# A change to a kernel

A Trainium2 kernel in Tile for eight cores. Each change is traced through the code before it is run; then its result is given, and at the end why.

## The inputs

From the reference program:

~~~python
kernel_name = 'mk_vit_tower_cls_d1_tok_img1024_r4_1e375f'
~~~

The reference program's inputs, by name, type and shape, before any split over the cores:

~~~text
x: bfloat16 [8, 512, 256, 4]
cls_tok: bfloat16 [1, 1, 256]
L0_tok_weight: bfloat16 [256, 4]
L0_tok_weighted_sum: bfloat16 [256, 256]
L0_attn_w_qkv: bfloat16 [768, 256]
L0_attn_b_qkv: bfloat16 [768]
L0_attn_w_out: bfloat16 [256, 256]
L0_attn_b_out: bfloat16 [256]
L0_ffn_W_router: bfloat16 [256, 8]
L0_ffn_W_gate: bfloat16 [8, 256, 512]
L0_ffn_b_gate: bfloat16 [8, 512]
L0_ffn_W_up: bfloat16 [8, 256, 512]
L0_ffn_b_up: bfloat16 [8, 512]
L0_ffn_W_out: bfloat16 [8, 512, 256]
L0_ffn_b_out: bfloat16 [8, 256]
~~~

## The kernel

This version passes the check below. Parts that the changes do not touch are left out, as marked.

~~~python
import numpy as np
import ml_dtypes
import concourse.bass as bass
from concourse import mybir
from concourse.libnrt import PhysicalAddress, logical_to_physical_core_id
from concourse.replica_groups import get_dma_mask_from_physical
BF = mybir.dt.bfloat16
F16 = mybir.dt.float16
U16 = mybir.dt.uint16
F32 = mybir.dt.float32
U32 = mybir.dt.uint32
I32 = mybir.dt.int32
ACT = mybir.ActivationFunctionType
OP = mybir.AluOpType
AX = mybir.AxisListType
NTOK = 513
NP = 528
NQ = 544
NG = 65
TT = 88
E = 8
HALVES = [(0, 257), (257, 271)]
NEWTON = 2
PIECES = [(0, 2), (2, 2), (4, 1), (5, 1)]
def input_shard_spec():
    return {"x": (("core_a", "core_b", "hbm"), None, None, None)}
def _consts():
    q = np.arange(128)
    ident = np.eye(128)
    blk = (q[:, None] // 16 == np.arange(8)[None, :]).astype(np.float64)
# ... lines 31 to 38 left out
def _consts16():
    q = np.arange(128)
    rep2 = 2.0 * (q[:, None] % 16 == q[None, :] % 16)
    itok = np.tile(1 + np.arange(NP)[None, :], (128, 1))
    tok = 1 + q[:, None] + TT * np.arange(6)[None, :]
    return np.concatenate([rep2, itok, tok], 1).astype(np.float16)
def kernel(tc, ins, outs):
# ... lines 46 to 52 left out
    with (
        tc.tile_pool(name="sb", bufs=1) as sb,
        tc.tile_pool(name="wk", bufs=2) as wk,
        tc.tile_pool(name="ps", bufs=4, space=bass.MemoryType.PSUM) as ps,
    ):
        def pst(name, tag="m"):
            return ps.tile([128, 512], F32, name=name, tag=tag, bufs=4 if tag == "m" else 2)
        def psb(name, tag="m"):
            return ps.tile([128, 1024], BF, name=name, tag=tag, bufs=4 if tag == "m" else 2)
# ... lines 62 to 88 left out
def _compute(tc, nc, ins, cnp, cdram, cnp16, cdram16, sb, wk, pst, psb, mine):
    pe, dve, act, pool = nc.tensor, nc.vector, nc.scalar, nc.gpsimd
    if True:
# ... lines 92 to 104 left out
        blk = cst[:, 128:136]
# ... lines 106 to 131 left out
        bout = sb.tile([8, 256], BF, name="bout")
# ... lines 133 to 135 left out
        wf = sb.tile([128, E, 4, 256], BF, name="wf")
        c16 = sb.tile([128, cnp16.shape[1]], F16, name="c16")
        nc.sync.dma_start(out=c16[:], in_=cdram16[:, :])
        rep2 = c16[:, 0:128]
        itok = c16[:, 128:128 + NP]
# ... lines 141 to 150 left out
        for _ in range(8):
            pe.matmul(wps[:, :], lhsT=warm[:, 0:128], rhs=warm[:, :], start=True, stop=True, skip_group_check=True)
# ... lines 153 to 172 left out
        o9 = sb.tile([TT, 9], I32, name="o9")
        h1b, hlo, sq2 = [], [], []
        for pi, (t0, nt) in enumerate(PIECES):
            cn = nt * TT
            for nm, lst in (("h1b", h1b), ("hlo", hlo), ("sqb", sq2)):
                lst.append(sb.tile([128, 2, cn + 40], BF, name=f"{nm}{pi}"))
        def pads():
            pool.memset(hnp[:, 0:1, :], 0.0)
            pool.memset(o9[:], 0)
            for pi, (t0, nt) in enumerate(PIECES):
                for lst in (h1b, hlo, sq2):
# ... lines 184 to 187 left out
        for d in range(4):
            dve.tensor_scalar(out=dg[:, 0, d, :], in0=ident, scalar1=wdf[:, 0, d:d + 1], scalar2=None, op0=OP.mult)
            act.mul(dg[:, 1, d, :], ident, wdf[:, 1, d:d + 1])
        wemb = sb.tile([128, 2, 4, 256], BF, name="wemb", tag="wemb")
        for oc in range(2):
            for ic in range(2):
                p = pst("wembp")
                pe.matmul(p[:, :], lhsT=ws[:, oc, ic * 128:(ic + 1) * 128], rhs=dg[:, oc].rearrange("p d o -> p (d o)"), start=True, stop=True)
                eng = act.copy if ic == 0 else dve.tensor_copy
                eng(out=wemb[:, ic, :, oc * 128:(oc + 1) * 128], in_=p[:, :].rearrange("p (d o) -> p d o", d=4))
        h32 = sb.tile([128, 2, NP], F32, name="h32")
        h16 = sb.tile([128, 2, NP], BF, name="h16")
        for t in range(4):
            p = psb("xtp")
# ... lines 202 to 206 left out
            eng = act.copy if t % 2 == 1 else dve.tensor_copy
            eng(out=xT[:, :, 1 + t * 128:1 + (t + 1) * 128], in_=p[:, :].rearrange("p (k n) -> p k n", k=8))
        def embed(c0, cn, oc):
            p = pst("hp")
            for k in range(8):
                pe.matmul(p[:, 0:cn], lhsT=wemb[:, k // 4, k % 4, oc * 128:(oc + 1) * 128], rhs=xT[:, k, c0:c0 + cn],
                          start=(k == 0), stop=(k == 7 and c0 > 0), skip_group_check=True)
            if c0 == 0:
                pe.matmul(p[:, 0:1], lhsT=clsr[0:1, oc * 128:(oc + 1) * 128], rhs=onerow[:, 0:1], start=False, stop=True, skip_group_check=True)
            act.copy(out=h16[:, oc, c0:c0 + cn], in_=p[:, 0:cn])
            dve.tensor_copy(out=h32[:, oc, c0:c0 + cn], in_=p[:, 0:cn])
        def ln_var(sq, nt, tag):
            var = pst("var", tag)
            for t in range(nt):
                for oc in range(2):
                    pe.matmul(var[0:TT, t:t + 1], lhsT=sq[:, oc, t * TT:(t + 1) * TT], rhs=ones[:, 0:1], start=(oc == 0), stop=(oc == 1), skip_group_check=True)
            return var
        def ln_rstd(var, nt, rs, y32=None):
            x_ = wk.tile([TT, 6], F32, name="lnx")[:, 0:nt]
            y_ = (wk.tile([TT, 6], F32, name="lny") if y32 is None else y32)[:, 0:nt]
            a_ = wk.tile([TT, 6], F32, name="lna")[:, 0:nt]
            dve.tensor_scalar(out=x_, in0=var[0:TT, 0:nt], scalar1=1e-5, scalar2=None, op0=OP.add)
            yield
            dve.tensor_scalar(out=a_.bitcast(I32), in0=x_.bitcast(I32), scalar1=1, scalar2=None, op0=OP.arith_shift_right)
            yield
            dve.tensor_scalar(out=y_.bitcast(I32), in0=a_.bitcast(I32), scalar1=-1.0, scalar2=float(0x5F3759DF), op0=OP.mult, op1=OP.add)
            yield
            for it in range(NEWTON):
                dve.tensor_tensor(out=a_, in0=y_, in1=y_, op=OP.mult)
                yield
                dve.scalar_tensor_tensor(out=a_, in0=a_, scalar=-0.5, in1=x_, op0=OP.mult, op1=OP.mult)
                yield
                if it == NEWTON - 1:
                    dve.scalar_tensor_tensor(out=rs[:, 0, 0:nt], in0=a_, scalar=1.5, in1=y_, op0=OP.add, op1=OP.mult)
                dve.scalar_tensor_tensor(out=y_, in0=a_, scalar=1.5, in1=y_, op0=OP.add, op1=OP.mult)
                yield
            dve.tensor_tensor(out=rs[:, 1, 0:nt], in0=y_, in1=rs[:, 0, 0:nt], op=OP.subtract)
            yield
        def ln_bcast(rs, t0, nt, tag):
            rb = pst("rb", tag)
            for t in range(nt):
                for k in range(2):
                    pe.matmul(rb[:, t * TT:(t + 1) * TT], lhsT=rs[:, k, t0 + t:t0 + t + 1].to_broadcast([TT, 128]), rhs=ident[0:TT, 0:TT], start=(k == 0), stop=(k == 1), skip_group_check=True)
            return rb[:, 0:nt * TT].unsqueeze(1).to_broadcast([128, 2, nt * TT])
        hc1 = sb.tile([128, 2, NP], F32, name="hc1", tag="hc")
        sq1 = sb.tile([128, 2, NP], BF, name="sq1", tag="sq")
        def mean1(c0, cn):
            mean = pst("mean", "t")
            for oc in range(2):
                pe.matmul(mean[:, 0:cn], lhsT=ones[:], rhs=h16[:, oc, c0:c0 + cn], start=(oc == 0), stop=(oc == 1))
            return mean
        def center1(mean, c0, cn):
            dve.tensor_tensor(out=hc1[:, :, c0:c0 + cn], in0=h32[:, :, c0:c0 + cn], in1=mean[:, 0:cn].unsqueeze(1).to_broadcast([128, 2, cn]), op=OP.subtract)
        def square1(c0, cn):
            act.activation(sq1[:, :, c0:c0 + cn], hc1[:, :, c0:c0 + cn], ACT.Square)
# ... lines 262 to 273 left out
        wpos = {sid: j for j, (sid, _) in enumerate(sets)}
        def windows(a, eng, tag="t"):
            grp = sets[a:a + 4]
            n = len(grp)
            p = psb("wop", tag)
# ... lines 279 to 281 left out
            eng(out=wsh[:, a:a + n, :], in_=p[:, 0:n * 256].rearrange("p (s c) -> p s c", s=n))
# ... lines 283 to 285 left out
        def router_weights():
            p = pst("wrm", "t")
            for kc in range(2):
                pe.matmul(p[:, 0:8], lhsT=nones[:], rhs=wr[:, kc, :], start=(kc == 0), stop=(kc == 1), skip_group_check=True)
            dve.tensor_tensor(out=wrf[:], in0=p[:, 0:8].unsqueeze(1).to_broadcast([128, 2, 8]), in1=wr[:], op=OP.add)
            dve.tensor_copy(out=wrh[:], in_=wrf[:])
            dve.tensor_tensor(out=wrl[:], in0=wrf[:], in1=wrh[:], op=OP.subtract)
# ... lines 293 to 296 left out
        for kc in range(2):
            p = psb("wtp", "t")
            for k in range(6):
                pe.transpose(p[:, k * 128:(k + 1) * 128], wqkv[:, k, kc * 128:(kc + 1) * 128], ident)
            wtp.append(p)
        windows(0, act.copy, "acc")
        var1 = ln_var(sq1, 6, "acc")
        for kc, p in enumerate(wtp):
            act.copy(out=wqT[:, kc, :], in_=p[:, 0:256])
            for dup in range(2):
                act.copy(out=wkT[:, kc, :, dup, :], in_=p[:, 256:512].rearrange("c (g d) -> c g d", d=16))
            act.copy(out=wvT[:, kc].rearrange("c d g -> c g d"), in_=p[:, 512:768].rearrange("c (g d) -> c g d", d=16))
        rs1 = wk.tile([TT, 2, 6], BF, name="lnrs")
# ... lines 310 to 312 left out
        dve.tensor_copy(out=blkf[:], in_=blk)
        lq = sb.tile([8, 4, 32], BF, name="lq")
        dve.tensor_copy(out=lq[:], in_=bq[:].unsqueeze(1).to_broadcast([8, 4, 32]))
        next(lnc)
        lk = sb.tile([16, 8, 16], BF, name="lk")
        dve.tensor_copy(out=lk[:], in_=bkv[:, 0, :].unsqueeze(1).to_broadcast([16, 8, 16]))
        lvt = sb.tile([16, 16], BF, name="lvt")
        p = psb("lvp", "acc")
# ... lines 321 to 324 left out
        dve.tensor_reduce(out=par16[:], in_=d16[0:16, :].rearrange("p (a t) -> p t a", t=2), axis=AX.X, op=OP.add)
        next(lnc)
        lv = sb.tile([16, 4, 2, 16], BF, name="lv")
        for d2 in range(2):
            dve.tensor_scalar(out=lv[:, :, d2, :], in0=lvt[:].unsqueeze(1).to_broadcast([16, 4, 16]), scalar1=par16[:, d2:d2 + 1], scalar2=None, op0=OP.mult)
            next(lnc)
        pair = sb.tile([16, 8], BF, name="pair")
        dve.tensor_tensor(out=pair[:], in0=d16[0:16, 0:16:2], in1=d16[0:16, 1:16:2], op=OP.add)
        next(lnc)
        bT = sb.tile([128, 32], F32, name="bT")
        p = pst("btp", "acc")
        pe.matmul(p[:, 0:8], lhsT=lq[:].rearrange("k a b -> k (a b)"), rhs=ident[0:8, 0:8], start=True, stop=True, skip_group_check=True)
        pe.matmul(p[:, 8:24], lhsT=lk[:].rearrange("k a b -> k (a b)"), rhs=ident[0:16, 0:16], start=True, stop=True, skip_group_check=True)
        pe.matmul(p[:, 24:32], lhsT=lv[:].rearrange("k a b c -> k (a b c)"), rhs=pair[:], start=True, stop=True, skip_group_check=True)
        dve.tensor_copy(out=bT[:], in_=p[:, 0:32])
        windows(4, act.copy, "t")
        for _ in lnc:
            pass
        boT = sb.tile([128, 2], F32, name="boT")
        p = pst("bop", "acc")
        for oc in range(2):
            pe.matmul(p[:, oc:oc + 1], lhsT=bo[0:1, oc * 128:(oc + 1) * 128], rhs=onerow[:, 0:1], start=True, stop=True, skip_group_check=True)
        dve.tensor_copy(out=boT[:], in_=p[:, 0:2])
        bguT = sb.tile([128, 64], F32, name="bguT")
        p = psb("bgp", "acc")
        pe.transpose(p[:, 0:64], bgu[:, :], ident[0:64, 0:64])
        act.copy(out=bguT[:], in_=p[:, 0:64])
        nident = sb.tile([128, 128], BF, name="nident")
        act.mul(nident[:], ident, -1.0)
        for (t0, nt) in ((0, 3), (3, 3)):
            c0, cn = t0 * TT, nt * TT
            rbb = ln_bcast(rs1, t0, nt, "m")
            dve.tensor_tensor(out=hn[:, :, c0:c0 + cn], in0=hc1[:, :, c0:c0 + cn], in1=rbb, op=OP.mult)
        windows(8, act.copy)
        for oc in range(2):
            pool.tensor_scalar(out=h32[:, oc, :], in0=h32[:, oc, :], scalar1=boT[:, oc:oc + 1], scalar2=None, op0=OP.add)
# ... lines 361 to 366 left out
        def qkv(nheads, per, width, boff, wsel, rsel, dst, on_act):
            for i, b0 in enumerate(range(0, nheads, per)):
                nb = min(per, nheads - b0)
                p = pst("qkv")
                n = nb * width
                for hh in range(nb):
                    for kc in range(2):
                        for v in range(4):
                            pe.matmul(p[32 * v:32 * v + 32, hh * width:(hh + 1) * width], lhsT=wsel(kc, b0 + hh), rhs=rsel(kc, v),
                                      start=(kc == 0), stop=(kc == 1), skip_group_check=True, tile_position=(0, 32 * v))
# ... lines 377 to 379 left out
                else:
                    dve.tensor_tensor(out=dst[:, :, b0:b0 + nb].rearrange("p g h -> p h g"), in0=p[:, 0:n].rearrange("p (h i) -> p h i", i=width),
                                      in1=bT[:, boff + b0:boff + b0 + nb].unsqueeze(2).to_broadcast([128, nb, width]), op=OP.add)
        qkv(8, 3, 136, 0, lambda kc, h: wqT[:, kc, 32 * h:32 * h + 32], lambda kc, v: hv[kc][:, :, v, :], qd, (0, 0, 0))
        for k in range(8):
            dve.tensor_scalar(out=qx[:, :, k, :], in0=qd[:], scalar1=blkf[:, k:k + 1], scalar2=None, op0=OP.mult)
# ... lines 386 to 389 left out
        for k in (0,):
            pool.tensor_scalar(out=vx[:, :, k, :], in0=vd[:], scalar1=blkf[:, k:k + 1], scalar2=None, op0=OP.mult)
# ... lines 392 to 394 left out
        st = [{} for _ in blocks]
        def scores(j, half):
            t0, t1 = blocks[j]
            if half == 0:
                st[j].update(s=pst("s"), m=(t1 - t0) * 4, nb=t1 - t0)
            s_ = st[j]["s"]
            for t in (range(t0, t0 + 3) if half == 0 else range(t0 + 3, t1)):
                for b in range(4):
                    for sp in range(2):
                        g = (2 * t + sp) * 4 + b
                        c = ((t - t0) * 4 + b) * 16
                        pe.matmul(s_[64 * sp:64 * sp + 64, c:c + 16], lhsT=qxv[:, g, :], rhs=kd[:, g, :], start=(t == t0 and b == 0), stop=False,
                                  skip_group_check=True, tile_position=(0, 64 * sp))
        def rowmax(j):
            m = st[j]["m"]
            mx = wk.tile([128, 24], BF, name="smx")
            dve.tensor_reduce(out=mx[:, 0:m], in_=st[j]["s"][:, 0:m * 16].rearrange("p (i g) -> p i g", g=16), axis=AX.X, op=OP.max)
            st[j]["mx"] = mx
        def expo(j):
            m, s_ = st[j]["m"], st[j]["s"]
            pe.matmul(s_[:, 0:m * 16].rearrange("p (i g) -> p i g", g=16), lhsT=nident[:], rhs=st[j]["mx"][:, 0:m].unsqueeze(2).to_broadcast([128, m, 16]), start=False, stop=True, skip_group_check=True)
            pex = wk.tile([128, 24, 16], BF, name="pex", bufs=3)
            act.activation(pex[:, 0:m], s_[:, 0:m * 16].rearrange("p (i g) -> p i g", g=16), ACT.Exp, scale=1.0 / 16.0)
            st[j]["pex"] = pex
        def norm(j, eng):
            m, pex = st[j]["m"], st[j]["pex"]
            zs = wk.tile([128, 24], F32, name="zs", bufs=3)
            dve.tensor_reduce(out=zs[:, 0:m], in_=pex[:, 0:m], axis=AX.X, op=OP.add)
            dve.reciprocal(out=zs[:, 0:m], in_=zs[:, 0:m])
            pn = wk.tile([128, 24, 2, 16], BF, name="pn", bufs=3)
            eng.tensor_tensor(out=pn[:, 0:m], in0=pex[:, 0:m].unsqueeze(2).to_broadcast([128, m, 2, 16]), in1=zs[:, 0:m].unsqueeze(2).unsqueeze(3).to_broadcast([128, m, 2, 16]), op=OP.mult)
            st[j]["pn"] = pn
        def transp(j):
            nb, pn = st[j]["nb"], st[j]["pn"]
            tp = psb("tp", "t")
            for t in range(nb):
                pe.transpose(tp[:, t * 128:(t + 1) * 128], pn[:, 4 * t:4 * t + 4].rearrange("p a b c -> p (a b c)"), ident)
            pt = wk.tile([128, 6, 128], BF, name="ptile")
            act.copy(out=pt[:, 0:nb, :], in_=tp[:, 0:nb * 128].rearrange("p (t c) -> p t c", c=128))
            st[j]["pt"] = pt
        def attend(j):
            t0, t1 = blocks[j]
            pt = st[j]["pt"]
            ov = pst("ov", "acc")
            i0, i1 = 4 * t0, min(4 * t1, NG)
            for t in range(t0, t1):
                for k8 in range(8):
# ... lines 442 to 445 left out
                    pe.matmul(ov[64 * s:64 * s + 64, (i - i0) * 16:(i - i0 + 1) * 16], lhsT=vxv[:, kap, :], rhs=pt[:, t - t0, k8 * 16:(k8 + 1) * 16],
                              start=True, stop=True, skip_group_check=True, tile_position=(0, 64 * s))
# ... lines 448 to 453 left out
        def vxd(k):
            dve.tensor_scalar(out=vx[:, :, k, :], in0=vd[:], scalar1=blkf[:, k:k + 1], scalar2=None, op0=OP.mult)
# ... lines 456 to 489 left out
        dve.tensor_scalar(out=oall[:, :, 64], in0=oall[:, :, 64], scalar1=blkf[:, 0:1], scalar2=None, op0=OP.mult)
# ... lines 491 to 495 left out
        rows = [(t0 * TT, nt * TT) for (t0, nt) in PIECES]
        NPC = len(PIECES)
# ... lines 498 to 504 left out
        for h in range(16):
            for par in range(2):
                s = (h + 8 * par) % 16
                base = 32 * h + (h + 8 * par) // 16
                jobs.append((h, par, s, base, 33 if par == 0 else 32))
                if s > 8:
                    jobs.append((h, par, 16 + s, base + 1, 32))
        ys = [None] * NPC
        def yview(pi):
            return ys[pi][:, :].rearrange("p (o n) -> p o n", o=2)[:, :, 0:rows[pi][1]]
        def cols(a, pi):
            c0, cn = rows[pi]
            return a[:, :, c0:c0 + cn]
        def body(a, pi):
            return a[pi][:, :, 0:rows[pi][1]]
        def outproj(pi):
            c0, cn = rows[pi]
            y = ys[pi] = pst("y")
            first = True
            for oc in range(2):
                yo = oc * 256
                for (h, par, sid, r0, nu) in jobs:
                    lo, hi = max(r0, c0), min(r0 + nu, c0 + cn)
                    if lo < hi:
                        a = par + 2 * (lo - r0)
                        n = hi - lo
                        pe.matmul(y[:, yo + lo - c0:yo + hi - c0], lhsT=wsh[:, wpos[sid], oc * 128:(oc + 1) * 128], rhs=oall[:, (h % 2) * 8 + h // 2, a:a + 2 * (n - 1) + 1:2],
                                  start=first, stop=False, skip_group_check=True)
                        first = False
                        yield
                if c0 + cn > NTOK:
                    pe.matmul(y[:, yo + NTOK - c0:yo + cn], lhsT=warm[0:8, 0:128], rhs=warm[0:8, 0:c0 + cn - NTOK], start=False, stop=False, skip_group_check=True)
# ... lines 537 to 539 left out
        def add_out(pi):
            dve.tensor_tensor(out=h1v(pi), in0=yview(pi), in1=cols(h32, pi), op=OP.add)
            act.copy(out=body(h1b, pi), in_=h1v(pi))
        def low_out(pi, eng):
            eng.tensor_tensor(out=body(hlo, pi), in0=h1v(pi), in1=body(h1b, pi), op=OP.subtract)
        def mean_out(pi):
            c0, cn = rows[pi]
            m = means[pi] = pst("mean", "m")
            for kc in range(2):
                pe.matmul(m[:, 0:cn], lhsT=nones[:], rhs=h1b[pi][:, kc, 0:cn], start=(kc == 0), stop=(kc == 1), skip_group_check=True)
        def center_out(pi):
            c0, cn = rows[pi]
            dve.tensor_tensor(out=cols(hc2, pi), in0=h1v(pi), in1=means[pi][:, 0:cn].unsqueeze(1).to_broadcast([128, 2, cn]), op=OP.add)
        def square_out(pi):
            act.activation(body(sq2, pi), cols(hc2, pi), ACT.Square)
        NV = [TT] * 5 + [NTOK - 5 * TT]
        mx = sb.tile([TT, 6, 8], F32, name="mx")
        ix = sb.tile([TT, 6, 8], U32, name="ix")
        oh = sb.tile([TT, 2, 6, 8], BF, name="oh")
        oht = sb.tile([TT, 2, 6, 8], F16, name="oht")
        ohm = sb.tile([TT, 2, 6, 8], F32, name="ohm")
        rf = sb.tile([TT, 2, 6], F32, name="rf")
        asl = sb.tile([TT, 2, 6, 128], F16, name="asl", tag="wemb")
        adl = sb.tile([TT, 2, 6, 128], F16, name="adl", tag="wqkv")
        zps = [None] * NPC
        lgb = []
        def logits(pi):
            nt = PIECES[pi][1]
            if pi % 2 == 0:
                lgb.append(pst("lg", "t"))
            p = zps[pi] = lgb[-1][:, (pi % 2) * 32:(pi % 2) * 32 + 32]
            terms = ((h1b, wrh), (h1b, wrl), (hlo, wrh))
            for j in range(nt):
                n = 0
                for a, w in terms:
                    for kc in range(2):
                        pe.matmul(p[:, j * 8:j * 8 + 8], lhsT=a[pi][:, kc, j * TT:j * TT + 128], rhs=w[:, kc, :], start=(n == 0), stop=(n == 2 * len(terms) - 1), skip_group_check=True)
                        n += 1
        def fronts():
            for pi, (j0, nt) in enumerate(PIECES):
                for j in range(nt):
                    dve.max(out=mx[:, j0 + j, :], in_=zps[pi][0:TT, j * 8:j * 8 + 8])
                    yield
            for pi, (j0, nt) in enumerate(PIECES):
                for j in range(nt):
                    dve.max_index(out=ix[:, j0 + j, :], in_max=mx[:, j0 + j, :], in_values=zps[pi][0:TT, j * 8:j * 8 + 8])
                    yield
            dve.tensor_tensor(out=oh[:], in0=iota8[0:TT, :].unsqueeze(1).unsqueeze(2).to_broadcast([TT, 2, 6, 8]),
                              in1=ix[:, :, 0:2].rearrange("p j k -> p k j").unsqueeze(3).to_broadcast([TT, 2, 6, 8]), op=OP.is_equal)
            yield
        cum = pst("cum", "acc")
        cst0 = [True]
        def cmm(o, lhsT, rhs):
            pe.matmul(o, lhsT=lhsT, rhs=rhs, start=cst0[0], stop=False, skip_group_check=True)
            cst0[0] = False
        def cumsum(js):
            for j in js:
                v = NV[j]
                for k in range(2):
                    cmm(cum[:, j * 8:j * 8 + 8], tri[0:v, :], oh[0:v, k, j, :])
                if j < 5:
                    for k in range(2):
                        cmm(cum[:, (j + 1) * 8:48].rearrange("p (j e) -> p j e", e=8), onesb[:, :], oh[:, k, j:j + 1, :].to_broadcast([TT, 5 - j, 8]))
        def totals():
            for j in range(6):
                for k in range(2):
                    cmm(cum[:, 64:72], onesb[0:NV[j], :], oh[0:NV[j], k, j, :])
        def onehots(dst, v):
            for j in range(0, 6, 2):
                for k in range(2):
                    dve.tensor_tensor(out=dst[:, k, j:j + 2, :], in0=i128[0:TT, :].unsqueeze(1).to_broadcast([TT, 2, 128]), in1=v[:, k, j:j + 2].unsqueeze(2).to_broadcast([TT, 2, 128]), op=OP.is_equal)
                    yield
        def rank():
            cv = cum[0:TT, 0:48].rearrange("p (j e) -> p j e", e=8).unsqueeze(1).to_broadcast([TT, 2, 6, 8])
            tmp = wk.tile([TT, 2, 6, 8], F32, name="rtmp")
            dve.tensor_tensor(out=tmp[:], in0=cv, in1=oh[:], op=OP.mult)
            yield
            dve.tensor_reduce(out=rf[:], in_=tmp[:], axis=AX.X, op=OP.add)
            yield
            dve.tensor_tensor(out=oht[:], in0=oh[:], in1=tokf[:].unsqueeze(1).unsqueeze(3).to_broadcast([TT, 2, 6, 8]), op=OP.mult)
            yield
            yield from onehots(asl, rf)
        stmp = sb.tile([TT, 2, 6, 9], F32, name="stmp")
        bt = sb.tile([TT, 2, 6, 8], F16, name="bt")
        btk = sb.tile([TT, 2, 6, 8], F16, name="btk")
        btw = sb.tile([TT, 2, 6, 8], F16, name="btw")
        ohw = sb.tile([TT, 2, 6, 8], F16, name="ohw")
        e9 = sb.tile([TT, 9], F32, name="e9")
# ... lines 628 to 659 stand in the diff
            rk = wk.tile([TT, 2, 6], I32, name="rk")
            rlo = wk.tile([TT, 2, 6], I32, name="rlo")
            rhi = wk.tile([TT, 2, 6], I32, name="rhi")
            yi = wk.tile([TT, 8], I32, name="yi")
            dve.tensor_copy(out=rk[:], in_=rf[:])
            dve.tensor_scalar(out=yi[:], in0=cum[0:TT, 64:72], scalar1=-1.0, scalar2=0.0, op0=OP.add, op1=OP.max)
            dve.scalar_tensor_tensor(out=ohm[:], in0=cv, scalar=128.0, in1=oh[:], op0=OP.is_ge, op1=OP.mult)
            yield
            dve.tensor_scalar(out=rlo[:], in0=rk[:], scalar1=127, scalar2=None, op0=OP.bitwise_and)
            dve.tensor_scalar(out=o9[:, 1:9], in0=yi[:], scalar1=7, scalar2=None, op0=OP.arith_shift_right)
            dve.tensor_scalar(out=rhi[:], in0=rk[:], scalar1=7, scalar2=None, op0=OP.arith_shift_right)
            yield
# ... lines 672 to 677 stand in the diff
            dve.tensor_tensor(out=stmp[:].rearrange("p k j e -> p (k j) e")[:, :, 0:8], in0=ohm[:].rearrange("p k j e -> p (k j) e"), in1=e9[:, 0:8].unsqueeze(1).to_broadcast([TT, 12, 8]), op=OP.mult)
            cmpt = wk.tile([TT, 8, 8], F32, name="cmpt")
            dve.tensor_tensor(out=cmpt[:], in0=e9[:, 1:9].unsqueeze(1).to_broadcast([TT, 8, 8]), in1=ctab[0:TT, :].rearrange("p (t e) -> p t e", e=8), op=OP.is_le)
            yield
            next(ad)
            ts = wk.tile([TT, 2, 6], F32, name="ts")
            dve.tensor_reduce(out=ts[:], in_=stmp[:], axis=AX.X, op=OP.add)
            et = wk.tile([TT, 8], F32, name="et")
            dve.tensor_reduce(out=et[:], in_=cmpt[:], axis=AX.X, op=OP.add)
            yield
            next(ad)
            dve.tensor_tensor(out=bt[:].rearrange("p k j s -> p (k j) s"), in0=i16[0:TT, 8:16].unsqueeze(1).to_broadcast([TT, 12, 8]), in1=ts[:].rearrange("p k j -> p (k j)").unsqueeze(2).to_broadcast([TT, 12, 8]), op=OP.is_equal)
            dve.tensor_scalar(out=eti[:], in0=et[:], scalar1=7.0, scalar2=None, op0=OP.min)
            dve.tensor_scalar(out=ohe[:], in0=et[0:8, :], scalar1=7.0, scalar2=iopf[0:8, :], op0=OP.min, op1=OP.is_equal)
            yield
            next(ad)
            dve.tensor_tensor(out=btk[:], in0=bt[:], in1=tokf[:].unsqueeze(1).unsqueeze(3).to_broadcast([TT, 2, 6, 8]), op=OP.mult)
# ... lines 695 to 751 stand in the diff
                act.copy(out=ewT[:, c0:c0 + cn], in_=p[0:8, 0:cn])
                yield
        def hnv(c0, cn):
            return hnp[:, 1 + c0:1 + c0 + cn, :].rearrange("p n k -> p k n")
        def ln2_rb(t0, nt):
            rb = pst("rb", "t")
            for t in range(nt):
                pe.matmul(rb[:, t * TT:(t + 1) * TT], lhsT=rs2[:, t0 + t:t0 + t + 1].to_broadcast([TT, 128]), rhs=ident[0:TT, 0:TT], start=True, stop=True, skip_group_check=True)
            return rb
        def ln2_hn(t0, nt):
            c0, cn = t0 * TT, nt * TT
            rb = ln2_rb(t0, nt)
            dve.tensor_tensor(out=hnv(c0, cn), in0=hc2[:, :, c0:c0 + cn], in1=rb[:, 0:cn].unsqueeze(1).to_broadcast([128, 2, cn]), op=OP.mult)
        def ln2_hn_pool(t0, nt):
            c0, cn = t0 * TT, nt * TT
            rb = ln2_rb(t0, nt)
            rbs = wk.tile([128, 176], F32, name="rbs")
            act.copy(out=rbs[:, 0:cn], in_=rb[:, 0:cn])
            pool.tensor_tensor(out=hnv(c0, cn), in0=hc2[:, :, c0:c0 + cn], in1=rbs[:, 0:cn].unsqueeze(1).to_broadcast([128, 2, cn]), op=OP.mult)
        def ln2_var():
            var = pst("var", "acc")
            for i in range(2):
                pe.matmul(var[:, 0:6], lhsT=onerow[0:1, 0:128], rhs=epsr[0:1, 6 * i:6 * i + 6], start=(i == 0), stop=False, skip_group_check=True)
            for pi, (t0, nt) in enumerate(PIECES):
                for j in range(nt):
                    for oc in range(2):
                        pe.matmul(var[:, t0 + j:t0 + j + 1], lhsT=sq2[pi][:, oc, j * TT:j * TT + 128], rhs=ones[:, 0:1], start=False, stop=(oc == 1), skip_group_check=True)
            return var
        def rstd2(var):
            x_ = var[0:TT, 0:6]
            y_ = wk.tile([TT, 6], F32, name="lny2")
            a_ = wk.tile([TT, 6], F32, name="lna2")
            dve.tensor_scalar(out=y_[:].bitcast(I32), in0=x_.bitcast(I32), scalar1=-0.5, scalar2=float(0x5F3759DF), op0=OP.mult, op1=OP.add)
            yield
            for it in range(NEWTON):
                dve.tensor_tensor(out=a_[:], in0=y_[:], in1=y_[:], op=OP.mult)
                yield
                dve.scalar_tensor_tensor(out=a_[:], in0=a_[:], scalar=-0.5, in1=x_, op0=OP.mult, op1=OP.mult)
                yield
                if it == NEWTON - 1:
                    dve.scalar_tensor_tensor(out=rs2[:], in0=a_[:], scalar=1.5, in1=y_[:], op0=OP.add, op1=OP.mult)
                    dve.scalar_tensor_tensor(out=y32[:], in0=a_[:], scalar=1.5, in1=y_[:], op0=OP.add, op1=OP.mult)
                else:
                    dve.scalar_tensor_tensor(out=y_[:], in0=a_[:], scalar=1.5, in1=y_[:], op0=OP.add, op1=OP.mult)
                yield
        def run(g, n=None):
            k = 0
            for _ in g:
                k += 1
                if n is not None and k >= n:
                    return
        def take(g, n=1):
            for _ in range(n):
                next(g, None)
        def zip_run(*gs):
            gs = list(gs)
            while gs:
                for g in list(gs):
                    try:
                        next(g)
                    except StopIteration:
                        gs.remove(g)
        dummy = []
        def warmup(n):
            if not dummy:
                dummy.append(pst("warmps"))
            for _ in range(n):
                pe.matmul(dummy[0][:, :], lhsT=warm[:, 0:128], rhs=warm[:, :], start=True, stop=True, skip_group_check=True)
        rs2 = wk.tile([TT, 6], BF, name="lnrs2")
        y32 = wk.tile([TT, 6], F32, name="y32")
        run(outproj(0))
        add_out(0)
        low_out(0, pool)
        run(outproj(1))
        add_out(1)
        low_out(1, pool)
        run(outproj(2))
        add_out(2)
        low_out(2, pool)
        mean_out(0)
        run(outproj(3))
        add_out(3)
        mean_out(1)
        center_out(0)
        logits(0)
        low_out(3, dve)
        logits(1)
        center_out(1)
        square_out(0)
        square_out(1)
        mean_out(2)
        logits(2)
        mean_out(3)
        logits(3)
        run(fronts())
        cumsum(range(6))
        center_out(2)
        square_out(2)
        center_out(3)
        square_out(3)
        totals()
        var = ln2_var()
        warmup(3)
        nr = rstd2(var)
        rk_ = rank()
        take(rk_)
        take(nr)
        take(rk_)
# ... lines 860 to 872 stand in the diff
        def load_regs():
# ... lines 874 to 879 stand in the diff
        sm = [sma[:, t, :] for t in range(16)]
        hus = {}
        sgs = {}
        def wsel(w, t, a, sl):
            if t < 8:
                return w[:, t, a, sl]
            return w[:, bass.ds(regs[t - 8], 1), a, sl].rearrange("p a b -> p (a b)")
        def bias(t, g):
            if t < 8:
# ... lines 889 to 981 stand in the diff
~~~

## The check

Each version is built for the chip and then run in the instruction-level simulator with its race detector on. The run must end, and the outputs must be finite and agree with the reference within bounds. A version can fail by a data race, a semaphore race, a deadlock, NaN or inf, wrong values, a read of memory that it has not written, or a refusal by the build. The simulator fills memory that was never written with NaN and refuses most reads of bytes that still belong to an earlier tile. Tile gives a tile its slot at its first write; tiles of one tag take their slots in the order in which the code first writes them, while other ready work may be reordered; a deadlock over slots is found when the kernel is built.

## Change 1, to the kernel above

~~~diff
--- before.py
+++ after.py
@@ -628,32 +628,31 @@
         xs_ = sb.tile([128, 16], F32, name="xslot")
         wsl = sb.tile([128, 16], F32, name="wslot")
         idx = sb.tile([128, 16, 8], U16, name="idx")
+        nov = sb.tile([TT, 1], I32, name="nov")
         eti = sb.tile([TT, 8], I32, name="eti")
         ohe = sb.tile([8, 8], BF, name="ohe")
         biasd = sb.tile([128, 8, 8], F32, name="biasd")
         hga = sb.tile([128, 16, 128, 2], BF, name="hga", tag="eC")
         hg = [hga[:, t] for t in range(16)]
-        def slotsum(a, b, tag="t"):
-            p = pst("xsl", tag)
+        def slotsum(a, b, p):
             n = 0
             for j in range(6):
                 for k in range(2):
-                    pe.matmul(p[:, 0:8], lhsT=a[0:NV[j], k, j, :], rhs=b[0:NV[j], k, j, :], start=(n == 0), stop=(n == 11), skip_group_check=True)
+                    pe.matmul(p, lhsT=a[0:NV[j], k, j, :], rhs=b[0:NV[j], k, j, :], start=(n == 0), stop=(n == 11), skip_group_check=True)
                     n += 1
-            return p
-        def indices(a, b, o):
-            p = slotsum(a, b, "m")
+        def indices(a, b, o, p, q):
+            slotsum(a, b, p)
             xb = wk.tile([128, 8, 8], F16, name="xb")
-            dve.tensor_tensor(out=xb[:], in0=p[:, 0:8].unsqueeze(2).to_broadcast([128, 8, 8]), in1=blk.unsqueeze(1).to_broadcast([128, 8, 8]), op=OP.mult)
-            yield
-            q = pst("idxp", "t")
-            pe.matmul(q[:, 0:64], lhsT=rep2, rhs=xb[:].rearrange("p t g -> p (t g)"), start=True, stop=True, skip_group_check=True)
-            dve.tensor_copy(out=idx[:, o:o + 8, :].rearrange("p t g -> p (t g)"), in_=q[:, 0:64])
-            dve.tensor_copy(out=xs_[:, o:o + 8], in_=p[:, 0:8])
-            yield
+            dve.tensor_tensor(out=xb[:], in0=p.unsqueeze(2).to_broadcast([128, 8, 8]), in1=blk.unsqueeze(1).to_broadcast([128, 8, 8]), op=OP.mult)
+            yield
+            pe.matmul(q, lhsT=rep2, rhs=xb[:].rearrange("p t g -> p (t g)"), start=True, stop=True, skip_group_check=True)
+            yield
+            dve.tensor_copy(out=idx[:, o:o + 8, :].rearrange("p t g -> p (t g)"), in_=q)
             for c in range(2):
                 t0 = o + 4 * c
                 pool.indirect_copy(hga[:, t0:t0 + 4].rearrange("p t n k -> p (t n) k"), hnp[:, :, :], idx[:, t0:t0 + 4, :].rearrange("p t g -> p (t g)"), i_know_this_is_slow=True)
+            yield
+            act.copy(out=xs_[:, o:o + 8], in_=p)
             yield
         def overflow():
             cv = cum[0:TT, 0:48].rearrange("p (j e) -> p j e", e=8).unsqueeze(1).to_broadcast([TT, 2, 6, 8])
@@ -672,6 +671,7 @@
             ad = onehots(adl, rlo)
             next(ad)
             dve.tensor_tensor_scan(out=e9[:], data0=dec9[0:TT, :], data1=o9[:], initial=7.0, op0=OP.add, op1=OP.add)
+            dve.tensor_scalar(out=nov[:], in0=e9[:, 8:9], scalar1=1.0, scalar2=None, op0=OP.add)
             dve.tensor_tensor(out=stmp[:, :, :, 8], in0=ix[:, :, 0:2].rearrange("p j k -> p k j"), in1=rhi[:], op=OP.add)
             yield
             next(ad)
@@ -695,57 +695,49 @@
             yield
             next(ad)
             yield
-        def overflow2():
-            yield from indices(adl, btk, 8)
-            p = pst("bdp", "t")
+        def bias_d():
+            p = misc[:, 80:144]
             for g in range(8):
                 pe.matmul(p[:, g * 8:(g + 1) * 8], lhsT=bge[:, g, :], rhs=ohe[:], start=True, stop=True, skip_group_check=True)
-            dve.tensor_copy(out=biasd[:].rearrange("p g t -> p (g t)"), in_=p[:, 0:64])
-            yield
+            act.copy(out=biasd[:].rearrange("p g t -> p (g t)"), in_=p)
         ewT = sb.tile([8, NP], BF, name="ewT")
         ow = sb.tile([TT, 2, 6, 8], BF, name="ow")
         def weights(y32):
             ex = wk.tile([TT, 6, 8], F32, name="ex")
-            dve.tensor_tensor(out=ex[:], in0=mx[:], in1=mx[:, :, 0:1].to_broadcast([TT, 6, 8]), op=OP.subtract)
-            yield
-            dve.tensor_tensor(out=ex[:], in0=ex[:], in1=y32[:].unsqueeze(2).to_broadcast([TT, 6, 8]), op=OP.mult)
+            pool.tensor_tensor(out=ex[:], in0=mx[:], in1=mx[:, :, 0:1].to_broadcast([TT, 6, 8]), op=OP.subtract)
+            pool.tensor_tensor(out=ex[:], in0=ex[:], in1=y32[:].unsqueeze(2).to_broadcast([TT, 6, 8]), op=OP.mult)
+            yield
             th = wk.tile([TT, 6, 8], F32, name="th")
             act.activation(th[:], ex[:], ACT.Tanh, scale=0.5)
             yield
             dn = wk.tile([TT, 6, 8], F32, name="dn")
-            dve.tensor_scalar(out=dn[:], in0=th[:], scalar1=-0.5, scalar2=0.5, op0=OP.mult, op1=OP.add)
+            pool.tensor_scalar(out=dn[:], in0=th[:], scalar1=-0.5, scalar2=0.5, op0=OP.mult, op1=OP.add)
             yield
             dve.reciprocal(out=dn[:], in_=dn[:])
             yield
-            dve.tensor_scalar(out=ex[:], in0=dn[:], scalar1=-1.0, scalar2=None, op0=OP.add)
+            pool.tensor_scalar(out=ex[:], in0=dn[:], scalar1=-1.0, scalar2=None, op0=OP.add)
             yield
             z = wk.tile([TT, 6], F32, name="z")
             dve.tensor_reduce(out=z[:], in_=ex[:], axis=AX.X, op=OP.add)
-            yield
             den = wk.tile([TT, 6], F32, name="den")
             dve.scalar_tensor_tensor(out=den[:], in0=z[:], scalar=1e-8, in1=dn[:, :, 1], op0=OP.mult, op1=OP.add)
-            yield
             dve.reciprocal(out=den[:], in_=den[:])
             yield
             w12 = wk.tile([TT, 2, 6], F32, name="w12")
-            dve.tensor_tensor(out=w12[:], in0=ex[:, :, 0:2].rearrange("p j k -> p k j"), in1=den[:].unsqueeze(1).to_broadcast([TT, 2, 6]), op=OP.mult)
-            yield
+            pool.tensor_tensor(out=w12[:], in0=ex[:, :, 0:2].rearrange("p j k -> p k j"), in1=den[:].unsqueeze(1).to_broadcast([TT, 2, 6]), op=OP.mult)
             w8 = w12[:].unsqueeze(3).to_broadcast([TT, 2, 6, 8])
-            dve.tensor_tensor(out=ohw[:], in0=oh[:], in1=w8, op=OP.mult)
-            yield
-            dve.tensor_tensor(out=btw[:], in0=bt[:], in1=w8, op=OP.mult)
-            yield
-            dve.tensor_tensor(out=ow[:], in0=oh[:], in1=w8, op=OP.mult)
-            yield
-            p = slotsum(asl, ohw)
-            dve.tensor_copy(out=wsl[:, 0:8], in_=p[:, 0:8])
-            yield
-            p = slotsum(adl, btw)
-            dve.tensor_copy(out=wsl[:, 8:16], in_=p[:, 0:8])
+            pool.tensor_tensor(out=ohw[:], in0=oh[:], in1=w8, op=OP.mult)
+            pool.tensor_tensor(out=btw[:], in0=bt[:], in1=w8, op=OP.mult)
+            pool.tensor_tensor(out=ow[:], in0=oh[:], in1=w8, op=OP.mult)
+            yield
+        def weights_pe():
+            slotsum(asl, ohw, misc[:, 144:152])
+            slotsum(adl, btw, misc[:, 152:160])
+            act.copy(out=wsl[:], in_=misc[:, 144:160])
             yield
             for pi, (t0, nt) in enumerate(PIECES):
                 c0, cn = rows[pi]
-                p = pst("ewtp", "t")
+                p = misc[:, 160 + 176 * (pi % 2):336 + 176 * (pi % 2)]
                 for j in range(nt):
                     for k in range(2):
                         pe.matmul(p[0:8, j * TT:(j + 1) * TT], lhsT=ow[:, k, t0 + j, :], rhs=ident[0:TT, 0:TT], start=(k == 0), stop=(k == 1), skip_group_check=True)
@@ -860,13 +852,13 @@
         take(nr)
         take(rk_)
         zip_run(nr, rk_)
-        ixs = indices(asl, oht, 0)
+        xi, xq = pst("xsl", "m"), pst("idxp", "t")
+        ixs = indices(asl, oht, 0, xi[:, 0:8], xq[:, 0:64])
         ln2_hn_pool(0, 2)
         ln2_hn(4, 2)
         take(ixs)
         ln2_hn(2, 2)
-        take(ixs)
-        take(ixs)
+        take(ixs, 3)
         warmup(4)
         run(overflow())
         regs = []
@@ -874,6 +866,9 @@
             _, r = nc.values_load_multi_w_load_instructions(eti[0:1, 0:8], engines=[mybir.EngineType.PE], min_val=0, max_val=7,
                                                             skip_runtime_bounds_check_because="the expert index is a count of eight comparisons, clamped to 7")
             regs.extend(r)
+        def load_count():
+            return nc.values_load(nov[0:1, 0:1], engines=[mybir.EngineType.PE, mybir.EngineType.Activation, mybir.EngineType.DVE], min_val=0, max_val=8,
+                                  skip_runtime_bounds_check_because="the count of 128-row tiles beyond one per expert is at most 8")
         eoa = sb.tile([128, 16, 256], BF, name="eoa", tag="wsh")
         sma = sb.tile([128, 16, NP], BF, name="sma", tag="u1")
         eo = [eoa[:, t, :] for t in range(16)]
@@ -889,93 +884,161 @@
                 c = (g // 4) * 32 + t * 4 + g % 4
                 return bguT[:, c:c + 1]
             return biasd[:, g, t - 8:t - 7]
+        ndown = [0]
         def down(t):
-            p = pst("eop", "acc")
+            o = 256 * (ndown[0] % 2)
+            ndown[0] += 1
             for mc in range(4):
-                pe.matmul(p[:, 0:256], lhsT=hus[t][:, mc, :], rhs=wsel(wf, t, mc, slice(0, 256)), start=(mc == 0), stop=(mc == 3), skip_group_check=True)
-            act.copy(out=eo[t], in_=p[:, 0:256])
-        def spread(t):
-            dve.tensor_scalar(out=sm[t], in0=itok, scalar1=xs_[:, t:t + 1], scalar2=wsl[:, t:t + 1], op0=OP.is_equal, op1=OP.mult)
+                pe.matmul(eop[:, o:o + 256], lhsT=hus[t][:, mc, :], rhs=wsel(wf, t, mc, slice(0, 256)), start=(mc == 0), stop=(mc == 3), skip_group_check=True)
+            act.copy(out=eo[t], in_=eop[:, o:o + 256])
+        def spread(t, eng):
+            eng.tensor_scalar(out=sm[t], in0=itok, scalar1=xs_[:, t:t + 1], scalar2=wsl[:, t:t + 1], op0=OP.is_equal, op1=OP.mult)
+        groups = [0]
+        def bank(name):
+            tag = "t" if (groups[0] // 2) % 3 == 0 and groups[0] < 24 else "m"
+            groups[0] += 1
+            return pst(name, tag)
         def gates_mm(t):
-            p = sgs[t] = pst("pg")
+            p = sgs[t]
             for mc in range(4):
                 for kc in range(2):
                     pe.matmul(p[:, mc * 128:(mc + 1) * 128], lhsT=wsel(wg, t, kc, slice(mc * 128, (mc + 1) * 128)), rhs=hg[t][:, :, kc], start=(kc == 0), stop=(kc == 1), skip_group_check=True)
                     yield
+        def gates(u):
+            for t in u:
+                sgs[t] = bank("pg")
+            return [gates_mm(t) for t in u]
         def gates_act(t):
             p = sgs[t]
             sg = sgs[t] = wk.tile([128, 4, 128], BF, name="sg", bufs=4)
             for mc in range(4):
                 act.activation(sg[:, mc, :], p[:, mc * 128:(mc + 1) * 128], ACT.Silu, bias=bias(t, mc))
         def ups_mm(t):
-            p = hus[t] = pst("pu")
+            p = hus[t]
             for mc in range(4):
                 for kc in range(2):
                     pe.matmul(p[:, mc * 128:(mc + 1) * 128], lhsT=wsel(wu, t, kc, slice(mc * 128, (mc + 1) * 128)), rhs=hg[t][:, :, kc], start=(kc == 0), stop=(kc == 1), skip_group_check=True)
                     yield
+        def ups(u):
+            for t in u:
+                hus[t] = bank("pu")
+            return [ups_mm(t) for t in u]
         def ups_dve(t):
             p = hus[t]
-            hu = hus[t] = wk.tile([128, 4, 128], BF, name="hu", bufs=4)
+            hu = hus[t] = wk.tile([128, 4, 128], BF, name="hu", bufs=6)
             for mc in range(4):
                 dve.scalar_tensor_tensor(out=hu[:, mc, :], in0=p[:, mc * 128:(mc + 1) * 128], scalar=bias(t, 4 + mc), in1=sgs[t][:, mc, :], op0=OP.add, op1=OP.mult)
-        spq = []
-        def spreads(n):
-            for _ in range(n):
-                if len(spq) < 16:
-                    spread(len(spq))
-                    spq.append(1)
+                yield
+        accs = []
+        def acc_bias():
+            a0, a1 = pst("acc0", "t"), pst("acc1", "t")
+            accs.extend([(a0, 0, 256), (a1, 0, 256), (misc, 0, 88), (misc, 256, 88)])
+            for pi in range(NPC):
+                c0, cn = rows[pi]
+                for dc in range(2):
+                    pe.matmul(accv(pi, dc), lhsT=bout[:, dc * 128:(dc + 1) * 128], rhs=ewT[:, c0:c0 + cn], start=(dc == 0 and pi < 3), stop=False, skip_group_check=True)
+        def accv(pi, dc):
+            a, o, w = accs[pi]
+            return a[:, o + dc * w:o + dc * w + rows[pi][1]]
+        def combine_tile(pi, t):
+            c0, cn = rows[pi]
+            for dc in range(2):
+                pe.matmul(accv(pi, dc), lhsT=eo[t][:, dc * 128:(dc + 1) * 128], rhs=sm[t][:, c0:c0 + cn], start=False, stop=False, skip_group_check=True)
         def combine(pi):
             c0, cn = rows[pi]
-            acc = pst("acc", "m")
-            for dc in range(2):
-                pe.matmul(acc[:, dc * 256:dc * 256 + cn], lhsT=bout[:, dc * 128:(dc + 1) * 128], rhs=ewT[:, c0:c0 + cn], start=(dc == 0), stop=False, skip_group_check=True)
-            for t in range(16):
-                for dc in range(2):
-                    pe.matmul(acc[:, dc * 256:dc * 256 + cn], lhsT=eo[t][:, dc * 128:(dc + 1) * 128], rhs=sm[t][:, c0:c0 + cn], start=False, stop=(t == 15), skip_group_check=True)
+            for t in CORDER:
+                combine_tile(pi, t)
                 yield
             fo = wk.tile([128, 2, 176], BF, name="fo")
-            dve.tensor_tensor(out=fo[:, :, 0:cn], in0=acc[:, :].rearrange("p (o n) -> p o n", o=2)[:, :, 0:cn], in1=body(h1b, pi), op=OP.add)
+            a, o, w = accs[pi]
+            dve.tensor_tensor(out=fo[:, :, 0:cn], in0=a[:, o:o + 2 * w].rearrange("p (o n) -> p o n", o=2)[:, :, 0:cn], in1=body(h1b, pi), op=OP.add)
             yield
             nt = PIECES[pi][1]
-            p = psb("fot", "t")
+            p = psb("fot", "m")
             for j in range(nt):
                 for dc in range(2):
                     pe.transpose(p[0:TT, j * 256 + dc * 128:j * 256 + (dc + 1) * 128], fo[:, dc, j * TT:(j + 1) * TT], ident)
             act.copy(out=mine[pi][:], in_=p[0:TT, 0:nt * 256].rearrange("p (t c) -> p t c", t=nt))
             yield
-        order = [(0,), (1,)] + [(2 + i, 8 + i) for i in range(6)] + [(14,), (15,)]
-        prev = []
-        done = 0
-        def background():
-            load_regs()
-            yield
-            yield from weights(y32)
-        bg = background()
-        for u in order:
-            zip_run(*[gates_mm(t) for t in u])
+        eop = pst("eop", "acc")
+        misc = pst("misc", "acc")
+        U = [(0, 1), (2, 3), (4, 8), (5, 9), (6, 10), (7, 11)]
+        CORDER = [0, 1, 2, 3, 8, 4, 9, 5, 10, 6, 7, 11]
+        take(ixs)
+        wts = weights(y32)
+        take(wts, 3)
+        ixd = indices(adl, btk, 8, misc[:, 0:8], misc[:, 16:80])
+        zip_run(*gates(U[0]))
+        for t in U[0]:
+            gates_act(t)
+        zip_run(*ups(U[0]))
+        take(ixd)
+        bias_d()
+        g1 = gates(U[1])
+        run(g1[0])
+        take(ixd)
+        run(g1[1])
+        run(ups_dve(0))
+        take(ixd)
+        run(ups_dve(1))
+        take(ixd)
+        for t in U[1]:
+            gates_act(t)
+        zip_run(*ups(U[1]))
+        load_regs()
+        for t in U[0]:
+            down(t)
+        run(ups_dve(2))
+        take(wts)
+        run(ups_dve(3))
+        take(wts, 2)
+        wpe = weights_pe()
+        for i in range(2, 6):
+            u = U[i]
+            zip_run(*gates(u))
             for t in u:
                 gates_act(t)
-            zip_run(*[ups_mm(t) for t in u])
-            if u[0] == 0:
-                run(overflow2())
-            for t in prev:
+            if i == 2:
+                take(wts, 2)
+            zip_run(*ups(u))
+            for t in U[i - 1]:
                 down(t)
-            take(bg, 2)
+            if i == 3:
+                take(wpe, 3)
+                for t in range(4):
+                    spread(t, pool)
+            if i == 4:
+                take(wpe, 3)
+                novr = load_count()
             for t in u:
-                ups_dve(t)
-                take(bg, 2)
-            done += len(u)
-            if done >= 8:
-                spreads(2 * len(u))
-            prev = u
-        run(bg)
-        for t in prev:
+                run(ups_dve(t))
+            if i >= 3:
+                for t in CORDER[4 + 3 * (i - 3):7 + 3 * (i - 3)]:
+                    spread(t, dve)
+        acc_bias()
+        def extra(u):
+            zip_run(*gates(u))
+            for t in u:
+                gates_act(t)
+            zip_run(*ups(u))
+            for t in u:
+                run(ups_dve(t))
+                spread(t, dve)
+                down(t)
+            for pi in range(NPC):
+                for t in u:
+                    combine_tile(pi, t)
+        with tc.If(novr > 4):
+            extra((12, 13))
+            with tc.If(novr > 6):
+                extra((14, 15))
+        cg = [combine(pi) for pi in range(NPC)]
+        run(cg[0], 10)
+        for t in U[5]:
             down(t)
-        spreads(16)
-        cg = [combine(pi) for pi in range(NPC)]
-        run(cg[0], 17)
+        run(cg[0], 3)
         for pi in range(1, NPC):
             run(cg[pi], 5)
             run(cg[pi - 1])
-            run(cg[pi], 12)
+            run(cg[pi], 8)
         run(cg[-1])
~~~

### Trace

1. Hunks in order.
- Hunk 1: adds `nov` [88,1] I32. `slotsum` and `indices` take PSUM views `p`, `q`. The `xs_` copy moves to ACT and comes after the gather.
- Hunk 2: writes `nov` from `e9[:, 8:9]` plus one.
- Hunk 3: `overflow2` becomes `bias_d` on `misc[:, 80:144]`. `weights` moves much work to Pool. `weights_pe` uses misc columns 144 to 512.
- Hunk 4: `xi` (tag m) and `xq` (tag t) for the first `ixs`.
- Hunk 5: `load_count` on PE, ACT and DVE.
- Hunk 6: `eop` and `misc` keep both acc slots; `bank` picks tag t or m; `hu` gets 6 buffers; accumulators `acc0`, `acc1` plus halves of misc; tiles 12 to 15 become conditional; a new schedule.

2. Generator counts for `ixs`. The yields of `indices` fall after xb, after the q matmul, after idx with the gather, and after the `xs_` copy. `take(ixs)` gives the first, `take(ixs, 3)` the other three, and the later `take(ixs)` ends it. So `xs_[:, 0:8]`, idx and hga for tiles 0 to 7 precede `gates(U[0])`. `ixd` gets four single takes, the last before `gates_act` of U[1], so hga 8 to 15 is written before U[2]=(4,8), the first user.

3. Do columns of misc destroy each other? `slotsum` fills 0:8 with twelve matmuls in a row. Next in code order is `bias_d`, `start=True` at 80:144, then q at 16:80. A start clears written-bits of the bank, not data, and 0:8 is already complete, so `act.copy(out=xs_..., in_=p)` still reads its sums. Weights use 144:152 and 152:160, each finished before the next start. ewT views are 160:336 and 336:512, exactly the bank's end. Piece 2 reuses 160, ordered by Tile after the copy of piece 0.

4. acc_bias on misc. `start=(dc == 0 and pi < 3)`: pieces 0 and 1 start acc0 and acc1. Piece 2 starts misc at 0:88 with M=128, clearing bits of all four quadrants. Piece 2 dc=1 writes 88:176, bits clear, so it overwrites. Piece 3 starts nothing and writes 256:344 and 344:432, also clear, also overwriting. The Trainium skill's PSUM page describes this idiom: one first flag per bank and quadrant, later groups on disjoint columns. All later `combine_tile` calls add. Nothing restarts misc, since `run(wpe)` work ended: take 3 gives wsl and pieces 0, 1; the next take 3 gives pieces 2, 3 and the end. ewT is therefore complete at i=4, before `acc_bias`.

5. `eop` halves: `o = 256 * (ndown[0] % 2)`. Each `down` issues four matmuls together; the other half is complete when a start clears its bits. A copy of that half still sees its data. Sound.

6. Slot cycles. Acc: cum and var are last read in overflow and rstd2, before misc's first write; eop's first write follows in `down(0)`. No later acc tile exists. Tag t: groups 0,1 / 6,7 / 12,13 / 18,19; the rest, 2 to 5, 8 to 11, 14 to 17, 20 to 23, use m. U[0] ups take m 2,3 and U[1] gates m 4,5: four slots, with xi and warmps already past their last uses. U[1] ups take t once `gates_act` of U[0] has read pg0 and pg1. U[2] gates 8,9 need pu0 and pu1, freed by `ups_dve(0)` and `(1)`, both earlier in code. acc0 and acc1 need groups 18,19, read by `ups_dve` at i=4. From group 24 on everything is m, and fot is m, so the held t slots block nothing.

7. Is `hu` with six slots enough when downs of 7 and 11 come after the If? At U[5], hus 6 and 10 are consumed by the downs at i=5, leaving 7 and 11. Inside the If 12, 13, 14, 15 need four more: six in all, and 12 and 13 are also consumed inside. No cycle.

8. `weights`: seven yields. `take(wts, 3)` covers the ex pair, tanh and dn; one take the reciprocal; two cover ex and den; two more at i=2 cover w12 to ow and the end. `weights_pe` first runs at i=3, so ohw, btw, ow exist. Pool operands are mx, y32, dn, ex, den, oh, bt: all SBUF, so the ban on PSUM for Pool is kept. Tile orders successive Pool instructions where their accesses conflict.

9. Spreads. At i=3 Pool does 0 to 3 after wsl is written; DVE does `CORDER[4:7]` = 8,4,9; i=4 does 5,10,6; i=5 does 7,11. All twelve are covered. Pool takes `is_equal` with two fp32 pointer scalars from SBUF; the Trainium skill does not say whether that op is barred on Pool. Earlier Pool code uses pointer scalars with mult. This stays a small build risk.

10. Downs against combine. `run(cg[0], 10)` covers 0,1,2,3,8,4,9,5,10,6. Downs: U[0] early, U[1] at i=2, U[2] at 3, U[3] at 4, U[4]=(6,10) at 5. All have eo. Then down 7, 11, and three steps: tiles 7, 11 and fo. Other pieces take 5+8=13, then fot. Counts agree with 12 tiles.

11. Is `nov` the number of overflow tiles? `o9[:, 1:9]` holds (n-1)>>7 per expert. A slot must be 7 + earlier extras + rhi, yet stmp adds ix + rhi, so e9[e] must be 7 + extras - e; with initial 7 and o9[0]=0, e9[8] = 7 + total - 8 = total - 1. Plus one gives total. The fill of dec9 is left out; the passing slot arithmetic forces all but its last entry, which is assumed to follow the same pattern. The largest total: two experts at 513 give 4+4=8, within max_val. So at total ≤ 4 only slots 8 to 11 matter; `> 4` adds 12, 13 and `> 6` adds 14, 15. Skipped tiles are never read: CORDER stops at 11. An unused slot among 8 to 11 has xs 0, wsl 0 and index 0, the zeroed `hnp[:, 0:1, :]`, so it adds zero.

12. The If itself. Its instructions run on PE (matmuls), ACT (Silu, copy) and DVE (ups_dve, spread): exactly the engines of `load_count`. The expert registers are used only by PE. Tile's If schedules its body as one unit and generates semaphores. Its needs, four m slots, two hu and more sg slots, are all released by earlier code. How the builder treats values loaded on three engines is not printed; no line contradicts it. The ordering of accumulations changes only rounding.

13. Remaining: biasd is written by ACT before `gates_act` of tile 8; `load_regs` precedes U[2]. `hu` grows by 2 KiB per partition and nov is tiny; the total cannot be formed.

14. Weighing: no certain fault found. The riskiest new access is the unstarted piece 3 in misc, closed by the start of piece 2 in `start=(dc == 0 and pi < 3)`. Left over are the If with three-engine values, Pool's is_equal and space. The forecast is a pass, with a build refusal or a deadlock around the If as the alternatives.

Verdict before the run: it passes the check (chance of passing: 71 in 100).

### Result

The version passed the check.

## Why change 1 passed

A near version deadlocked:

~~~text
concourse.bass_interp.DeadlockException: Deadlock detected!
Tile every2_2362 (needed by I-2365, InstRemoteDMABroadcastHostgenTriggerAnt from kernel.py::67) is waiting for a slot of tag 'eC' of pool 'sb' (bufs=1); all of that tag's slots are held by hga_1187.
Tile hu_2102 (needed by I-2055, BassTileConditionalBlock from kernel.py::1031) is waiting for a slot of tag 'hu' (without tag= or offset=, a tile's tag is its name) of pool 'wk' (bufs=4); only 2 of that tag's slots are held (by hu_2033, hu_2038), but this control-flow block can't start until as many are free as its body uses.
[cut]
~~~

From that version to this one:

~~~diff
--- before.py
+++ after.py
@@ -896,5 +896,5 @@
         groups = [0]
         def bank(name):
-            tag = "t" if (groups[0] // 2) % 3 == 0 else "m"
+            tag = "t" if (groups[0] // 2) % 3 == 0 and groups[0] < 24 else "m"
             groups[0] += 1
             return pst(name, tag)
@@ -926,5 +926,5 @@
         def ups_dve(t):
             p = hus[t]
-            hu = hus[t] = wk.tile([128, 4, 128], BF, name="hu", bufs=4)
+            hu = hus[t] = wk.tile([128, 4, 128], BF, name="hu", bufs=6)
             for mc in range(4):
                 dve.scalar_tensor_tensor(out=hu[:, mc, :], in0=p[:, mc * 128:(mc + 1) * 128], scalar=bias(t, 4 + mc), in1=sgs[t][:, mc, :], op0=OP.add, op1=OP.mult)
~~~

The easiest place to break is the conditional block. `extra((12, 13))` and the nested `extra((14, 15))` are traced after `acc_bias()`, but `for t in U[5]: down(t)` follows them. So hu of tiles 7 and 11 stay held across the block, which itself makes four hu tiles.

The deciding rule comes from the message: a control-flow block "can't start until as many are free as its body uses". The near version had `bufs=4`, with two slots held (by hu_2033 and hu_2038, likely tiles 7 and 11) and two free. The block waited for downs placed after it. With `bufs=6`, two held slots leave four free, one for each hu tile that the body makes.

Tag t, which has two buffers, would have been short of slots too. After `acc_bias()` both belong to `acc0` and `acc1`, which `combine` reads only after the block. Without `groups[0] < 24`, groups 24 and 25, and in the inner arm 30 and 31, would have asked for t. The new condition sends all eight in-block banks to m, whose earlier users are read before the block. Whether t alone would have stopped the build is not run: the printed part of the message names only hu and eC. The eC line, waiting on `hga_1187`, is likely a consequence, since the block still reads `hga`.

On a chip. No chip run of this version is shown, and a pass in the simulator leaves that open.

The trace in hindsight. Step 7 decided it: two hu tiles held plus four in the block make six, the value of `bufs`. Step 6 closed the t side with "From group 24 on everything is m".

Step 12 is false in "two hu": the two arms make four, as step 7 itself counts, and the message shows that two free slots were too few. Step 4 is false in "run(wpe)": the code drains that generator with two `take(wpe, 3)`. Step 8's Pool operand list omits `th` and `w12`, both SBUF tiles.

Step 14 named piece 3 in `misc` as the riskiest access, while the near version broke at the block. The pass settles the doubts about `is_equal` on Pool, space and the count loaded on three engines for the build and simulator. Step 11 rested on the left-out fill of `dec9`.

To carry over. When work moves into a Tile conditional block, add the slots needed by the tiles that its body makes of each tag, nested arms included, to those held across it for readers that must run after it, and compare the sum with `bufs`. The tiles made may outnumber a tag's slots: the eight m banks of this block share the four slots of tag m, and the version passed.
